# A change to a kernel

A Trainium2 kernel in raw Bass. Each change is traced through the code before it is run; then its result is given, and at the end why.

## The inputs

From the reference program:

~~~python
kernel_name = 'mk_vit_tower_d2_tok_img1024_r4_12b890'
~~~

The reference program's inputs, by name, type and shape:

~~~text
x: float32 [64, 3, 96, 96]
L0_tok_W: float32 [256, 768]
L0_tok_b: float32 [256]
L0_tok_cls_token: float32 [1, 1, 256]
L0_tok_pos_enc: float32 [1, 37, 256]
L0_attn_Wqkv: float32 [256, 768]
L0_attn_bqkv: float32 [768]
L0_attn_Wout: float32 [256, 256]
L0_attn_bout: float32 [256]
L0_attn_rel_emb: float32 [257, 16]
L0_ffn_sg: float32 [704, 256]
L0_ffn_su: float32 [704, 256]
L0_ffn_sd: float32 [256, 704]
L0_ffn_rg: float32 [7, 704, 256]
L0_ffn_ru: float32 [7, 704, 256]
L0_ffn_rd: float32 [7, 256, 704]
L0_ffn_wr: float32 [7, 256]
L0_ffn_rb: float32 [7]
L1_attn_Wq: float32 [256, 256]
L1_attn_Wk: float32 [256, 256]
L1_attn_Wv: float32 [256, 256]
L1_attn_Wo: float32 [256, 256]
L1_attn_bo: float32 [256]
L1_ffn_w_gate: int32 [768, 256]
L1_ffn_w_up: int32 [768, 256]
L1_ffn_w_down: int32 [256, 768]
~~~

## The kernel

This version passes the check below. Parts that the changes do not touch are left out, as marked.

~~~python
from collections import namedtuple
from contextlib import ExitStack
import concourse.bass as bass
import numpy as np
from concourse import mybir
ALU = mybir.AluOpType
ACT = mybir.ActivationFunctionType
# ... lines 8 to 13 stand in the diff
T = (SIDE // PATCH) ** 2 + 1
D = 256
DK = D // P
PK = CHANNELS * PATCH * PATCH // P
EK = PK + 1
ADDED = T + 2
TOKENS = IMAGES * T
GI = 8
GROUPS = IMAGES // GI
N = GI * T
PAIRS = GI // 2
W2 = 2 * T
PITCH = 64
NPAD = (GI - 1) * T + PITCH
HEADS = 16
HD = D // HEADS
HG = P // HD
HP = HEADS // 2
EXPERTS = 7
I0, I1 = 704, 768
SCALE1 = 1.0 / 127.0
EPS = 1e-5
BIG = 3.0e38
XW = D + 1
REGION = TOKENS + P
TILES = (2 * TOKENS + EXPERTS * (P - 1)) // P
SPARE = TILES - 2 * TOKENS // P
KT_MAX = -(-TOKENS // P)
# ... lines 42 to 47 stand in the diff
def vit_kernel(nc, xT, onehot, embW, embAdd, consts, qkv0, qkvb0, wo0, wob0, bias0, qkv1, wo1, wob1,
               gu0, dn0, ew, rT, rb, gu1, dn1, xs, ys, out):
    with ExitStack() as ctx:
        def sb(name, shape, dt=F32):
            return ctx.enter_context(nc.sbuf_tensor(name, shape, dt))
        def sem(name):
            return ctx.enter_context(nc.semaphore(name))
        ps = ctx.enter_context(nc.psum_tensor("ps", [P, 8, 512], F32))
        h = sb("h", [P, DK, TOKENS])
        cst = sb("cst", [P, CONST.width])
        ident, mean_w, ones = CONST.of(cst, "ident"), CONST.of(cst, "mean"), CONST.of(cst, "ones")
        before = CONST.of(cst, "before")[0:W2]
        headmask, prio = CONST.of(cst, "headmask"), CONST.of(cst, "prio")
# ... lines 61 to 101 stand in the diff
        cen = sb("cen", [P, DK, N])
        squ = sb("squ", [P, DK, N])
        lnv = sb("lnv", [P, N])
        rsd = sb("rsd", [P, N])
        xn = [sb(f"xn{b}", [P, DK, N]) for b in range(2)]
        vts = sb("vts", [P, PAIRS * 2 * XW])
        VT = vts[:, 0:DK * GI * 2 * PITCH].rearrange("p (c i a k) -> p c i a k", c=DK, i=GI, a=2)
# ... lines 109 to 111 left out
        Vb = [sb(f"Vb{b}", [P, 2, HP, 2 * HD]) for b in range(2)]
        mx = [sb(f"mx{b}", [P, HEADS]) for b in range(2)]
        sm = [sb(f"sm{b}", [P, HEADS]) for b in range(2)]
        rs = [sb(f"rs{b}", [P, HEADS]) for b in range(2)]
        shared = sb("shared", [P, EW])
        gu0_w = shared[:, 0:DK * 2 * I0].rearrange("p (c n) -> p c n", c=DK)
        dn0_w = shared[:, DK * 2 * I0:EW].rearrange("p (j n) -> p j n", j=6)
# ... lines 119 to 126 left out
        Hd = [sb(f"Hd{b}", [P, N]) for b in range(2)]
# ... lines 128 to 134 left out
        slots_f = sb("slots_f", [W2, 2, GROUPS, PAIRS])
        slots = sb("slots", [W2, 2, GROUPS, PAIRS], U32)
        slot_g = [sb(f"slot_g{b}", [W2, 2, PAIRS], U32) for b in range(2)]
        ends = sb("ends", [1, EXPERTS], I32)
        zero_x = sb("zero_x", [P, XW])
        table = sb("table", [1, 2, TILES], I32)
# ... lines 141 to 162 stand in the diff
        LOOPED = (GROUPS - 2) // 2
        def over_tiles(eng, step):
# ... lines 165 to 175 left out
        def over_body(eng, l, step):
            first, body, last = ORDERS[l]
# ... lines 178 to 183 left out
        def _(sp):
# ... lines 185 to 203 left out
            sp.wait_ge(s_scat, 128 * GROUPS)
            sp.wait_ge(s_pad, 16 * EXPERTS)
            sp.wait_ge(s_junk, 16 * SPARE)
            sp.wait_ge(s_table, 1)
            def load(t, b):
                row = sp.value_load(table[0:1, 1, bass.ds(t, 1)], min_val=0, max_val=ROWS - P)
                sp.dma_start(xt[b][:], xs[bass.ds(row, P), :]).then_inc(s_xt[b], 16)
            load(0, 0)
            load(1, 1)
            with sp.Fori(0, (TILES - 3) // 2) as i:
                for b in range(2):
                    sp.wait_ge(E.hd, FREE + 4 * i + 2 * b + 2)
                    load(2 * i + b + 2, b)
# ... lines 217 to 224 stand in the diff
                sp.wait_ge(F[1].y, FREE + 2 * g + 2)
                sp.dma_start(out[:, :, group(g)], h[:, :, group(g)]).then_inc(s_out, 16)
            sp.wait_ge(s_out, 16 * GROUPS)
        @block.gpsimd
        def _(pool):
            def km(a, l, n, p, b):
                pool.wait_ge(a.S_mm, n + 1)
                for c in range(DK):
                    src = KT[:, c, p * W2:(p + 1) * W2].unsqueeze(1).to_broadcast([P, HG, W2])
                    ins = pool.tensor_tensor(Km[p % 2][:, c], src, headmask.unsqueeze(2).to_broadcast([P, HG, W2]),
                                             ALU.mult)
                ins.then_inc(a.km, 1)
            def norm(s, g, b):
# ... lines 238 to 248 stand in the diff
                first, body, last = ORDERS[l]
                def step(g, b, X, more):
                    km(a, l, 4 * g + 2, 2, b)
                    km(a, l, 4 * g + 3, 3, b)
                    if more:
# ... lines 254 to 259 stand in the diff
                more = l == 1
                step(0, 0, first, more)
                with pool.Fori(0, (GROUPS - 4) // 2) as i:
                    for k in (1, 2):
                        step(2 * i + k, k % 2, body, more)
                step(GROUPS - 3, 1, body, more)
                step(GROUPS - 2, 0, body, False)
                step(GROUPS - 1, 1, last, False)
            def scatter(s, g, b):
                pool.wait_ge(s.r, RCHAIN * (g + 1))
                pool.wait_ge(s.rowA, FREE + g + 1)
                pool.wait_ge(s.rowB, FREE + g + 1)
                pool.sem_inc(s_turn, 1)
                for p in range(PAIRS):
                    for k in range(2):
                        pool.indirect_dma_start(xs, bass.IndirectOffsetOnAxis(slot[b][:, k, p:p + 1], 0),
                                                rows_x[b][:, p, k, :], None).then_inc(s_scat, 16)
# ... lines 277 to 289 stand in the diff
                over_groups(pool, step)
            def stores():
                pool.sem_inc(E.stored, FREE)
                def store(t, b):
# ... lines 294 to 296 left out
                    pool.sem_inc(E.stored, 1)
# ... lines 298 to 314 left out
            pool.memset(zero_t[:], 0.0).then_inc(s_zero, 1)
            pool.memset(QT[:, :, N:], 0.0).then_inc(s_zero, 1)
            pool.memset(vts[:], 0.0).then_inc(s_zero, 1)
            for b in range(2):
                pool.memset(Pr[b], 0.0).then_inc(s_zero, 1)
                pool.memset(Vb[b][:], 0.0).then_inc(s_zero, 1)
                pool.memset(On[b], 0.0).then_inc(s_zero, 1)
            pool.memset(bias[0][:], 0.0).then_inc(s_zero, 1)
            pool.memset(bias[1][:], 0.0).then_inc(s_zero, 1)
            pool.wait_ge(s_bias, 32)
            for l in range(2):
                for q in (0, PITCH):
                    tab = bias[l][q:q + T]
# ... lines 328 to 338 stand in the diff
            gather(1, 1)
            attention(1)
            ffn(1)
# ... lines 342 to 349 stand in the diff
            act.dma_start(r_w[:], rT).then_inc(s_rw, 16)
            act.dma_start(r_b[:], rb).then_inc(s_rw, 16)
            act.dma_start(gu0_w, gu0).then_inc(s_shw, 16)
            act.dma_start(dn0_w, dn0).then_inc(s_shw, 16)
            act.wait_ge(s_zero, 13)
            for q in (0, PITCH):
                act.dma_start(bias[0][q:q + T], bias0).then_inc(s_bias, 16)
            act.sem_inc(emb_cp, FREE)
            with act.Fori(0, GROUPS // 2) as i:
                for b in range(2):
                    g = 2 * i + b
                    act.wait_ge(emb_mm, FREE + g + 1)
                    act.activation(h[:, :, group(g)], ps[:, 2 * b:2 * b + 2, 0:N], ACT.Copy).then_inc(emb_cp, 1)
            def squares(s, g):
                act.wait_ge(s.cen, FREE + g + 1)
                act.activation(squ[:], cen[:], ACT.Square).then_inc(s.squ, 1)
            def deviation(s, g, bk):
                act.wait_ge(s.var_mm, g + 1)
# ... lines 368 to 377 stand in the diff
                    if k < 2 * DK:
                        dst, src = (QT, KT)[k // DK][:, k % DK, 0:N], ps[:, bk, 0:N]
                    else:
                        dst = VT[:, k % DK, :, :, 0:T]
                        src = ps[:, bk, 0:N].rearrange("p (i t) -> p i t", t=T).unsqueeze(2).to_broadcast([P, GI, 2, T])
                    act.activation(dst, src, ACT.Identity,
                                   bias=qkv_b[:, k:k + 1] if l == 0 else zero_t[:]).then_inc(a.proj, 1)
                def exps(n, p):
                    act.wait_ge(a.sc, FREE + n + 1)
                    act.wait_ge(a.PT_mm, n + 1)
                    act.wait_ge(a.sum, n + 1)
                    act.activation(Pr[p % 2][:, :, 0:T], Sc[p % 2], ACT.Exp).then_inc(a.ex, 1)
                def probs_t(n, p):
                    act.wait_ge(a.PT_mm, FREE + n + 1)
                    act.wait_ge(a.O_mm, n + 1)
                    src = ps[:, 4:6, :].rearrange("p b (h i q) -> p (b h) i q", h=HP // 2, i=2)[:, :, :, 0:T]
                    act.activation(PTs[p % 2], src, ACT.Copy).then_inc(a.PTs, 1)
# ... lines 395 to 402 stand in the diff
                    for half in range(2):
                        rows = slice(half * PITCH, half * PITCH + PITCH)
                        cols = slice(half * HD, half * HD + HD)
                        src = ps[rows, bk, :].rearrange("p (r w) -> p r w", w=2 * HD)[:, :, cols]
                        dst = Vb[p % 2][rows].rearrange("p i h w -> p (i h) w")[:, :, cols]
                        ins = act.activation(dst, src, ACT.Copy)
# ... lines 409 to 419 stand in the diff
                exps(0, 0)
                def step(g, b, X, turn):
                    n = 4 * g
                    values(n + 1, 1, X.bank("V1"))
# ... lines 424 to 429 left out
                    values(n + 2, 2, X.bank("V2"))
                    probs_t(n + 1, 1)
                    if not X.last:
# ... lines 433 to 443 stand in the diff
                            project(g + 1, 1 - b, k, X.bank(f"proj{k}"))
                    probs_t(n + 3, 3)
                    if not X.last:
                        for k in (4, 5):
                            project(g + 1, 1 - b, k, X.bank(f"proj{k}"))
                    out_t(n + 2, 2, X.bank("OT2"))
                    if not X.last:
                        values(n + 4, 0, X.bank("V0n"))
# ... lines 452 to 493 stand in the diff
                s = E
                for buf_free in (s.ht,):
                    act.sem_inc(buf_free, FREE)
                def gate(t, half):
                    act.wait_ge(s.gu_mm, 2 * t + half + 1)
                    act.activation(Sgt[:, half * IH:(half + 1) * IH], ps[:, half, 0:IH], ACT.Silu).then_inc(s.sg, 1)
                def hidden_t(t):
# ... lines 501 to 503 left out
                    act.activation(HTs[0:I0 - 5 * P, 5], ps[0:I0 - 5 * P, 5, P:2 * P], ACT.Copy).then_inc(s.ht, 1)
# ... lines 505 to 518 left out
        def _(dve):
            def centre(s, g, bk):
                dve.wait_ge(s.mean_mm, g + 1)
                dve.tensor_tensor(cen[:], h[:, :, group(g)], ps[:, bk, 0:N].unsqueeze(1).to_broadcast([P, DK, N]),
# ... lines 523 to 529 stand in the diff
                    dve.wait_ge(a.S_mm, FREE + n + 1)
                    dve.wait_ge(a.ex, n + 1)
                    src = ps[:, 2 * b:2 * b + 2, :].rearrange("p b (h k) -> p (b h) k", k=PITCH)[:, :, 0:T]
                    dve.scalar_tensor_tensor(out=Sb[b], in0=src, scalar=HD ** -0.5, in1=bias[l][:],
                                             op0=ALU.mult, op1=ALU.add).then_inc(a.sb, 1)
                    dve.wait_ge(a.sb, FREE + n + 1)
                    dve.tensor_reduce(mx[b][:], Sb[b], AX_X, ALU.max).then_inc(a.mx, 1)
                    dve.wait_ge(a.mx, FREE + n + 1)
                    dve.tensor_tensor(Sc[b], Sb[b], mx[b][:].unsqueeze(2).to_broadcast([P, HEADS, T]),
                                      ALU.subtract).then_inc(a.sc, 1)
                def sums(n, p):
                    b = p % 2
                    dve.wait_ge(a.ex, FREE + n + 1)
                    dve.tensor_reduce(sm[b][:], Pr[b][:, :, 0:T], AX_X, ALU.add).then_inc(a.sum, 1)
                    dve.wait_ge(a.sum, FREE + n + 1)
                    dve.reciprocal(rs[b][:], sm[b][:]).then_inc(a.rs, 1)
                def normalise(n, p, bk):
                    b = p % 2
                    dve.wait_ge(a.O_mm, FREE + n + 1)
                    dve.wait_ge(a.rs, FREE + n + 1)
                    dve.wait_ge(a.OT_mm, n + 1)
                    for i in range(2):
                        r = slice(i * PITCH, i * PITCH + T)
                        ins = dve.tensor_tensor(On[b][r].rearrange("p (h d) -> p h d", d=HD),
# ... lines 554 to 559 stand in the diff
                    dve.scalar_tensor_tensor(out=hm, in0=ps[:, bk, 0:N], scalar=out_b[l][:, m:m + 1], in1=hm,
                                             op0=ALU.add, op1=ALU.add).then_inc(a.res, 1)
                def add_routed(g, c, bk):
# ... lines 563 to 568 stand in the diff
                    add_routed(0, 1, 7)
                centre(a, 0, 6)
                softmax_in(0, 0)
                def step(g, b, X, turn):
                    n = 4 * g
                    if l == 1 and not X.last:
                        add_routed(g + 1, 0, X.bank("comb0"))
                        add_routed(g + 1, 1, X.bank("comb1"))
# ... lines 577 to 582 stand in the diff
                    normalise(n, 0, X.bank("O0"))
                    softmax_in(n + 2, 2)
                    if not X.first:
# ... lines 586 to 613 stand in the diff
                def t(i):
                    return rt[R, i].rearrange("p (a e) -> p a e", e=EXPERTS)
                def c(i):
                    return rt[R, i, 0:PAIRS]
                def wide(i):
                    return c(i).unsqueeze(2).to_broadcast([W2, PAIRS, EXPERTS])
                def linker(base):
                    done[0] = 0
                    def link(ins):
                        ins.then_inc(s.r, 1)
                        done[0] += 1
                        dve.wait_ge(s.r, base + done[0])
# ... lines 626 to 665 left out
                def table_of_tiles():
# ... lines 667 to 681 left out
                    used, tri = cut(at_a, 0, EXPERTS, KT_MAX), cut(at_a, 136, EXPERTS, EXPERTS)
# ... lines 683 to 705 left out
                    at = slots_f[:].rearrange("p k g a -> p (k g a)")
# ... lines 707 to 713 left out
                    dve.tensor_tensor(slots[:].rearrange("p k g a -> p (k g a)"), at_b[R, 0:n], at, ALU.add)\
                        .then_inc(C.slots, 1)
                    yield
                def add_y(g):
                    dve.wait_ge(s.dn_mm, FREE + 6 * g + 6)
                    for m in range(DK):
                        hm = h[:, m, group(g)]
                        dve.tensor_tensor(hm, hm, ps[:, 4 + m, 0:N], ALU.add).then_inc(s.y, 1)
                centre(s, 0, 6)
# ... lines 723 to 729 stand in the diff
                        if l == 0 and last and j < TABLE_PIECES:
                            next(pieces)
# ... lines 732 to 737 left out
            def routed():
                s = E
                for buf_free in (s.xt, s.hd, s.y):
                    dve.sem_inc(buf_free, FREE)
# ... lines 742 to 744 left out
                def gate(t, b, half):
                    dve.wait_ge(s.sg, 2 * t + half + 1)
                    cols = slice(half * IH, (half + 1) * IH)
# ... lines 748 to 774 left out
            dve.wait_ge(s_tab, 4)
# ... lines 776 to 778 left out
            dve.wait_ge(A[0].res, FREE + 2 * GROUPS)
            ffn(0)
            routed()
            dve.wait_ge(F[0].y, FREE + 2 * GROUPS)
            attention(1)
            dve.wait_ge(A[1].res, FREE + 2 * GROUPS)
            ffn(1)
        @block.tensor
# ... lines 787 to 792 stand in the diff
                for b in range(2):
                    g = 2 * i + b
                    pe.wait_ge(s_x[b], 16 * i + 16)
                    pe.wait_ge(emb_cp, g + 1)
                    for m in range(DK):
                        o = ps[:, 2 * b + m, 0:N]
                        cols = slice(m * P, m * P + P)
# ... lines 800 to 814 left out
            def attention(l):
# ... lines 816 to 818 left out
                def read_out(name, g):
# ... lines 820 to 823 left out
                    elif kind == "O":
                        pe.wait_ge(a.On, FREE + n + 1)
                    elif kind == "OT":
                        pe.wait_ge(a.OTs, FREE + n + 1)
                    elif kind == "comb":
                        pe.wait_ge(C.h, 2 * (g + 1) + k + 1)
                    elif kind == "mean":
                        pe.wait_ge(a.cen, FREE + g + 2)
                    elif kind == "var":
                        pe.wait_ge(a.lnv, FREE + g + 2)
                    elif kind == "proj":
                        pe.wait_ge(a.proj, FREE + 6 * (g + 1) + k + 1)
# ... lines 836 to 844 stand in the diff
                    pe.wait_ge(a.sb, n + 1)
                    for c in range(DK):
                        for i in range(2):
                            o = ps[i * PITCH:(i + 1) * PITCH, 2 * (p % 2) + c, :].rearrange("p (h k) -> p h k", k=PITCH)
                            q0 = (2 * p + i) * T
                            ins = mm(o[:, :, 0:T], QT[:, c, q0:q0 + PITCH], Km[p % 2][:, c, :, i * T:(i + 1) * T])
                    ins.then_inc(a.S_mm, 1)
                def values(n, p, b, bk):
                    for i in range(2):
                        for c in range(DK):
                            src = VT[:, c, 2 * p + i].rearrange("p a k -> p (a k)")
# ... lines 856 to 864 left out
                def outputs(n, p, bk):
                    pe.wait_ge(a.PTs, FREE + n + 1)
                    pe.wait_ge(a.Vb, FREE + n + 1)
# ... lines 868 to 872 left out
                def outputs_t(n, p, bk):
                    pe.wait_ge(a.On, FREE + n + 1)
                    for c in range(DK):
                        ins = pe.transpose(ps[:, bk, c * P:(c + 1) * P], On[p % 2][:, c * P:(c + 1) * P], ident)
                    ins.then_inc(a.OT_mm, 1)
# ... lines 878 to 884 stand in the diff
                    for p in range(PAIRS):
                        for k in range(2):
                            ins = mm(ps[:, bk, p * W2:(p + 1) * W2], yg[b][:, p, k, c * P:(c + 1) * P],
                                     ident[0:W2, 0:W2], k == 0, k == 1)
                    ins.then_inc((C.mm0, C.mm1)[c], 1)
                if l == 1:
                    pe.sem_inc(C.mm0, FREE)
                    pe.sem_inc(C.mm1, FREE)
                    for c in range(DK):
                        routed_out(0, 0, 0, c, 6 + c)
# ... lines 895 to 900 stand in the diff
                    elif k == 1:
                        pe.wait_ge(a.lnv, FREE + 1)
                    else:
                        pe.wait_ge(a.proj, FREE + k - 1)
                    project(0, 0, k, 6 + k % 2)
                scores(0, 0, 0)
                pe.wait_ge(a.proj, FREE + 6)
                values(0, 0, 0, 7)
                def step(g, b, X, turn):
                    n = 4 * g
                    def at(name, do, *args):
# ... lines 912 to 955 left out
                    if not X.last:
                        scores(n + 4, 0, 1 - b)
                        pe.wait_ge(a.proj, FREE + 6 * g + 12)
                        at("V0n", values, n + 4, 0, 1 - b)
                    else:
                        at("O3", outputs, n + 3, 3)
                        at("OT3", outputs_t, n + 3, 3)
# ... lines 963 to 988 stand in the diff
                        pe.wait_ge(s.xn, FREE + g + 1)
                        pe.wait_ge(s.cen, FREE + g + 1)
                        for p in range(PAIRS):
                            for c in range(DK):
                                ins = mm(ps[0:W2, 6, p * EXPERTS:(p + 1) * EXPERTS], xn[b][:, c, p * W2:(p + 1) * W2],
                                         r_w[:, c], c == 0, c == DK - 1)
                        ins.then_inc(s.lg_mm, 1)
# ... lines 996 to 1003 left out
                def counts(g):
                    if l == 0:
# ... lines 1006 to 1015 left out
                        ins.then_inc(s.cnt_mm, 1)
                mean(s, 0, 6)
                variance(s, 0, 7)
                logits(0, 0)
                if l == 0:
# ... lines 1021 to 1031 stand in the diff
                            pe.wait_ge(s.rowA, FREE + g + 1)
                            token_rows(g, b, 1)
                        if j == 2 and not last:
                            if l == 0:
                                pe.wait_ge(s.r, RCHAIN * (g + 1))
                            mean(s, g + 1, 6)
                        if j == 4 and not last:
                            if l == 0:
# ... lines 1040 to 1052 stand in the diff
                def tile_in(t, b, turn):
                    pe.wait_ge(s_xt[b], 16 * turn + 16)
                    pe.wait_ge(s.xt, FREE + t)
# ... lines 1056 to 1058 left out
                def gate_up_half(t, b, half, w):
                    pe.wait_ge(s.xt, FREE + t + 1)
                    pe.wait_ge(s.hd, FREE + 2 * t + half - 1)
                    for u in range(2):
                        for c in range(DK):
                            at = c * 2 * I0 + u * I0 + half * IH
# ... lines 1065 to 1105 left out
            pe.wait_ge(s_attw, 16 * 5)
            pe.wait_ge(s_zero, 13)
            pe.wait_ge(emb_cp, FREE + GROUPS)
            attention(0)
# ... lines 1110 to 1127 stand in the diff
class Packed:
    def __init__(self, **widths):
        self.at, self.width = {}, 0
        for name, w in widths.items():
            self.at[name] = (self.width, w)
# ... lines 1133 to 1138 left out
class Turn:
# ... lines 1140 to 1142 left out
        self.first, self.last = last_two[0] is None, "out0" in self.order
    @staticmethod
    def parts(name):
# ... lines 1146 to 1149 left out
    def bank(self, name):
        return 6 + self.order.index(name) % 2
# ... lines 1152 to 1157 left out
ORDERS = [(Turn(merge + _FIRST, (None, "V0n")), Turn(merge + _BODY, ("OT2", "V0n")), Turn(_LAST, ("OT2", "V0n")))
          for merge in ("", "comb0 comb1 ")]
_INS = "xT onehot embW embAdd consts qkv0 qkvb0 wo0 wob0 bias0 qkv1 wo1 wob1 gu0 dn0 ew rT rb gu1 dn1".split()
def kernel(**inputs):
# ... lines 1162 to 1165 left out
    def rows(w):
        return w.reshape(-1, P, w.shape[1]).transpose(1, 0, 2)
    def cols(b):
# ... lines 1169 to 1174 left out
    at = np.arange(N)
# ... lines 1176 to 1190 left out
    def gate_up(g, u):
        parts = [w[a:a + P] for a in range(0, g.shape[0], P) for w in (g, u)]
        return rows(np.concatenate(parts, axis=0).T)
    def down(d):
        w = d.T
        pad = -w.shape[0] % P
        return rows(np.concatenate([w, np.zeros((pad, D), w.dtype)], axis=0))
# ... lines 1198 to 1226 left out
    args = [nc.dram_tensor(k, a.shape, mybir.dt.from_np(a.dtype), kind="ExternalInput").ap() for k, a in arrays.items()]
# ... lines 1228 to 1234 left out
~~~

## The check

Each version is built for the chip and then run in the instruction-level simulator with its race detector on. The run must end, and the outputs must be finite and agree with the reference within bounds. A version can fail by a data race, a semaphore race, a deadlock, NaN or inf, wrong values, a read of memory that it has not written, or a refusal by the build. The simulator fills memory that was never written with NaN and refuses most reads of bytes that still belong to an earlier tile.

## Change 1, to the kernel above

~~~diff
--- before.py
+++ after.py
@@ -8,6 +8,7 @@
 F32 = mybir.dt.float32
 I32 = mybir.dt.int32
 U32 = mybir.dt.uint32
+F32R = mybir.dt.float32r
 AX_X = mybir.AxisListType.X
 P = 128
 IMAGES, CHANNELS, SIDE, PATCH = 64, 3, 96, 16
@@ -42,6 +43,7 @@
 ROWS = EXPERTS * REGION + SPARE * P
 EW = DK * 2 * I0 + 6 * D
 IH = I0 // 2
+ALL = slice(None)
 FREE = 2
 def hidden_chunks(width):
     return [min(P, width - a) for a in range(0, width, P)]
@@ -61,41 +63,42 @@
         region0 = CONST.of(cst, "region0")
         eps_t = sb("eps_t", [P, 1])
         zero_t = sb("zero_t", [P, 1])
+        arena_at = -(-nc.sbuf_base // 32) * 32
         arena = sb("arena", [P, EXPERTS * EW])
         used = [0]
-        def carve(*shape, rows=P, dt=F32):
-            n = int(np.prod(shape))
-            flat = arena[0:rows, used[0]:used[0] + n]
-            used[0] += n
+        def carve(name, *shape, rows=P, dt=F32):
+            t = nc.alloc_sbuf_tensor_at(name, [rows, *shape], dt, offset=arena_at + 4 * used[0])
+            used[0] += -(-int(np.prod(shape)) // 8) * 8
             assert used[0] <= EXPERTS * EW
-            flat = flat if dt == F32 else flat.bitcast(dt)
-            names = "abcd"[:len(shape)]
-            return flat.rearrange(f"p ({' '.join(names)}) -> p {' '.join(names)}",
-                                  **{k: w for k, w in zip(names[1:], shape[1:])})
-        KT = carve(DK, N)
-        Km = [carve(DK, HG, W2) for b in range(2)]
-        Sb = [carve(HEADS, T) for b in range(2)]
+            return t[:]
+        def halves(name, *shape):
+            return [carve(f"{name}_{part}", *shape, dt=F32R) for part in ("hi", "lo")]
+        KT = carve("KT", DK, N)
+        Km = [carve(f"Km{b}", DK, HG, W2) for b in range(2)]
+        Sb = [carve(f"Sb{b}", HEADS, T) for b in range(2)]
         Sc = Sb
-        PTs = [carve(HP, 2, T) for b in range(2)]
-        OTs = carve(DK, N)
-        QT = carve(DK, NPAD)
-        On = [carve(D) for b in range(2)]
+        PTs = [carve(f"PTs{b}", HP, 2, T) for b in range(2)]
+        OTs = halves("OTs", DK, N)
+        xa = halves("xa", DK, N)
+        QT = carve("QT", DK, NPAD)
+        On = [carve(f"On{b}", D) for b in range(2)]
+        qkv_w, out_w = carve("qkv_w", DK, 3 * D), carve("out_w", DK, D)
+        qkv_p, out_p = halves("qkv_p", DK, 3 * D), halves("out_p", DK, D)
         both = used[0]
-        emb_w = carve(PK, D)
-        emb_a = carve(D, rows=ADDED)
-        one_s = carve(N, rows=ADDED)
-        x_in = carve(2, PK, N)
-        qkv_w, out_w = [carve(DK, 3 * D)], [carve(DK, D)]
+        emb_w = carve("emb_w", PK, D)
+        emb_a = carve("emb_a", D, rows=ADDED)
+        one_s = carve("one_s", N, rows=ADDED)
+        x_in = carve("x_in", 2, PK, N)
         used[0] = both
-        qkv_w.append(carve(DK, 3 * D))
-        out_w.append(carve(DK, D))
-        gu1_at = used[0]
-        gu1_i = carve(DK, 2 * I1, dt=I32)
-        dn1_i = carve(6, D, dt=I32)
-        used[0] = gu1_at
-        gu1_w = carve(DK, 2 * I1)
-        dn1_w = carve(6, D)
-        yg = [carve(PAIRS, 2, D, rows=W2) for b in range(2)]
+        gu1_i = carve("gu1_i", DK, 2 * I1, dt=I32)
+        dn1_i = carve("dn1_i", 6, D, dt=I32)
+        merge = used[0]
+        yg = [carve(f"yg{b}", PAIRS, 2, D, rows=W2) for b in range(2)]
+        used[0] = merge
+        gu1_p, dn1_p = halves("gu1_p", DK, 2 * I1), halves("dn1_p", 6, D)
+        used[0] = 0
+        xf1 = [halves(f"xf1_{b}", DK, N) for b in range(2)]
+        Hf1 = [halves(f"Hf1_{b}", N) for b in range(2)]
         qkv_b = sb("qkv_b", [P, 3 * DK])
         out_b = [sb(f"out_b{l}", [P, DK]) for l in range(2)]
         bias = [sb(f"bias{l}", [P, HEADS, T]) for l in range(2)]
@@ -141,22 +144,24 @@
         s_cst, s_embw, s_out = sem("s_cst"), sem("s_embw"), sem("s_out")
         s_x = [sem("s_x0"), sem("s_x1")]
         s_attw, s_bias, s_rw, s_w1 = sem("s_attw"), sem("s_bias"), sem("s_rw"), sem("s_w1")
-        s_shw, s_exw, s_attw1 = sem("s_shw"), sem("s_exw"), sem("s_attw1")
+        s_shw, s_exw = sem("s_shw"), sem("s_exw")
         s_scat, s_junk, s_pad, s_table, s_t = sem("s_scat"), sem("s_junk"), sem("s_pad"), sem("s_table"), sem("s_t")
         s_ends = sem("s_ends")
+        s_upper, s_lower = sem("s_upper"), sem("s_lower")
         s_xt, s_yt = [sem("s_xt0"), sem("s_xt1")], sem("s_yt")
         s_turn = sem("s_turn")
         s_gat = [sem("s_gat0"), sem("s_gat1")]
-        s_zero, s_tab, s_deq = sem("s_zero"), sem("s_tab"), sem("s_deq")
+        s_zero, s_tab = sem("s_zero"), sem("s_tab")
         emb_mm, emb_cp = sem("emb_mm"), sem("emb_cp")
         def group(g, w=N):
             return bass.ds(g * N, w)
         def counted(names, prefix):
             return namedtuple("Semaphores", names)(*[sem(prefix + n) for n in names.split()])
         A = [counted("mean_mm var_mm proj_mm S_mm PT_mm V_mm O_mm OT_mm out_mm "
-                     "cen squ lnv rsd xn proj km sb mx sc ex sum rs PTs Vb On OTs res", f"a{l}_") for l in range(2)]
-        F = [counted("mean_mm var_mm lg_mm cnt_mm rowA_mm rowB_mm gu_mm dn_mm cen squ lnv rsd xn sent lg rowA rowB "
-                     "sg hd y r r_ex", f"f{l}_") for l in range(2)]
+                     "cen squ lnv rsd xn xh xl proj km sb mx sc ex sum rs PTs Vb On OTh OTs res", f"a{l}_") for l in range(2)]
+        ffn_sems = "mean_mm var_mm gu_mm dn_mm cen squ lnv rsd xn xh xl sg hd hh hl y"
+        routing_sems = " lg_mm cnt_mm rowA_mm rowB_mm sent lg rowA rowB r r_ex"
+        F = [counted(ffn_sems + routing_sems, "f0_"), counted(ffn_sems, "f1_")]
         E = counted("xt_mm gu_mm ht_mm y_mm xt sg hd ht y stored", "e_")
         C = counted("mm0 mm1 slots slot h", "c_")
         block = ctx.enter_context(nc.Block())
@@ -217,8 +222,8 @@
             sp.wait_ge(E.hd, FREE + 2 * TILES - 4)
             load(TILES - 1, 0)
             sp.wait_ge(E.y_mm, TILES)
-            sp.dma_start(qkv_w[1], qkv1).then_inc(s_attw1, 16)
-            sp.dma_start(out_w[1], wo1).then_inc(s_attw1, 16)
+            sp.dma_start(qkv_w, qkv1).then_inc(s_attw, 16)
+            sp.dma_start(out_w, wo1).then_inc(s_attw, 16)
             sp.dma_start(gu1_i, gu1).then_inc(s_w1, 16)
             sp.dma_start(dn1_i, dn1).then_inc(s_w1, 16)
             with sp.Fori(0, GROUPS) as g:
@@ -238,11 +243,18 @@
                 pool.wait_ge(s.rsd, FREE + g + 1)
                 pool.tensor_tensor(xn[b][:], cen[:], rsd[:].unsqueeze(1).to_broadcast([P, DK, N]),
                                    ALU.mult).then_inc(s.xn, 1)
+            def lower_x(s, g, b, x):
+                pool.wait_ge(s.xh, g + 1)
+                pool.tensor_tensor(x[1], xn[b][:], x[0].bitcast(F32), ALU.subtract).then_inc(s.xl, 1)
             def attention(l):
                 a = A[l]
+                pool.wait_ge(s_upper, 2 * l + 2)
+                pool.tensor_tensor(qkv_p[1], qkv_w, qkv_p[0].bitcast(F32), ALU.subtract).then_inc(s_lower, 1)
+                pool.tensor_tensor(out_p[1], out_w, out_p[0].bitcast(F32), ALU.subtract).then_inc(s_lower, 1)
                 pool.sem_inc(a.xn, FREE)
                 pool.sem_inc(a.km, FREE)
                 norm(a, 0, 0)
+                lower_x(a, 0, 0, xa)
                 pool.wait_ge(a.proj, FREE + 4)
                 km(a, l, 0, 0, 0)
                 km(a, l, 1, 1, 0)
@@ -254,6 +266,7 @@
                         gather(g + 2, b)
                     if not X.last:
                         norm(a, g + 1, 1 - b)
+                        lower_x(a, g + 1, 1 - b, xa)
                         pool.wait_ge(a.proj, FREE + 6 * g + 10)
                         km(a, l, 4 * g + 4, 0, 1 - b)
                         km(a, l, 4 * g + 5, 1, 1 - b)
@@ -277,13 +290,18 @@
             def ffn(l):
                 s = F[l]
                 pool.sem_inc(s.xn, FREE)
-                pool.sem_inc(s.sent, FREE)
+                if l == 0:
+                    pool.sem_inc(s.sent, FREE)
                 norm(s, 0, 0)
+                if l == 1:
+                    lower_x(s, 0, 0, xf1[0])
                 def step(g, b, last):
                     if l == 0:
                         scatter(s, g, b)
                     if not last:
                         norm(s, g + 1, 1 - b)
+                        if l == 1:
+                            lower_x(s, g + 1, 1 - b, xf1[1 - b])
                     if l == 0:
                         pool.wait_ge(s_scat, 128 * (g + 1))
                         pool.sem_inc(s.sent, 1)
@@ -328,11 +346,15 @@
                     pool.affine_select(out=tab, in_=tab, compare_op=ALU.is_ge, fill=-BIG, base=0,
                                        pattern=[[0, HEADS], [-1, T]], channel_multiplier=1).then_inc(s_tab, 1)
             pool.wait_ge(s_cst, 16)
+            pool.wait_ge(s_tab, 4)
             attention(0)
             ffn(0)
             pool.memset(prs[:], 0.0)
             pool.memset(vts[:], 0.0)
             stores()
+            pool.memset(QT[:, :, N:], 0.0)
+            for b in range(2):
+                pool.memset(On[b], 0.0)
             pool.sem_inc(C.slot, FREE)
             pool.wait_ge(C.slots, 1)
             gather(0, 0)
@@ -342,8 +364,8 @@
         @block.scalar
         def _(act):
             act.dma_start(cst[:], consts).then_inc(s_cst, 16)
-            act.dma_start(qkv_w[0], qkv0).then_inc(s_attw, 16)
-            act.dma_start(out_w[0], wo0).then_inc(s_attw, 16)
+            act.dma_start(qkv_w, qkv0).then_inc(s_attw, 16)
+            act.dma_start(out_w, wo0).then_inc(s_attw, 16)
             for l, ob in enumerate((wob0, wob1)):
                 act.dma_start(out_b[l][:], ob).then_inc(s_attw, 16)
             act.dma_start(qkv_b[:], qkvb0).then_inc(s_attw, 16)
@@ -368,10 +390,16 @@
                 act.activation(lnv[:], ps[:, bk, 0:N], ACT.Ln, bias=eps_t[:]).then_inc(s.lnv, 1)
                 act.wait_ge(s.lnv, FREE + g + 1)
                 act.activation(rsd[:], lnv[:], ACT.Exp, bias=zero_t[:], scale=-0.5).then_inc(s.rsd, 1)
+            def upper_x(s, g, b, x):
+                act.wait_ge(s.xn, FREE + g + 1)
+                act.activation(x[0], xn[b][:], ACT.Copy).then_inc(s.xh, 1)
             def attention(l):
                 a = A[l]
                 act.preload_act_table_set("natural_log_exp_and_others")
-                for buf_free in (a.squ, a.lnv, a.rsd, a.proj, a.ex, a.PTs, a.Vb, a.OTs):
+                act.wait_ge(s_attw, 16 * (5, 7)[l])
+                act.activation(qkv_p[0], qkv_w, ACT.Copy).then_inc(s_upper, 1)
+                act.activation(out_p[0], out_w, ACT.Copy).then_inc(s_upper, 1)
+                for buf_free in (a.squ, a.lnv, a.rsd, a.proj, a.ex, a.PTs, a.Vb):
                     act.sem_inc(buf_free, FREE)
                 def project(g, b, k, bk):
                     act.wait_ge(a.proj_mm, 6 * g + k + 1)
@@ -395,8 +423,8 @@
                 def out_t(n, p, bk):
                     act.wait_ge(a.OT_mm, FREE + n + 1)
                     src = ps[:, bk, 0:DK * P].rearrange("p (c i q) -> p c i q", c=DK, i=2)[:, :, :, 0:T]
-                    dst = OTs[:, :, p * W2:(p + 1) * W2].rearrange("p c (i q) -> p c i q", i=2)
-                    act.activation(dst, src, ACT.Copy).then_inc(a.OTs, 1)
+                    dst = OTs[0][:, :, p * W2:(p + 1) * W2].rearrange("p c (i q) -> p c i q", i=2)
+                    act.activation(dst, src, ACT.Copy).then_inc(a.OTh, 1)
                 def values(n, p, bk):
                     act.wait_ge(a.V_mm, n + 1)
                     act.wait_ge(a.O_mm, n + 1)
@@ -409,11 +437,13 @@
                     ins.then_inc(a.Vb, 1)
                 def dequantise():
                     act.wait_ge(s_w1, 32)
-                    act.activation(gu1_w, gu1_i, ACT.Copy, scale=SCALE1).then_inc(s_deq, 1)
-                    act.activation(dn1_w, dn1_i, ACT.Copy, scale=SCALE1).then_inc(s_deq, 1)
+                    act.wait_ge(C.h, 2 * GROUPS)
+                    act.activation(gu1_p[0], gu1_i, ACT.Copy, scale=SCALE1).then_inc(s_upper, 1)
+                    act.activation(dn1_p[0], dn1_i, ACT.Copy, scale=SCALE1).then_inc(s_upper, 1)
                 first, body, last = ORDERS[l]
                 squares(a, 0)
                 deviation(a, 0, 7)
+                upper_x(a, 0, 0, xa)
                 for k in range(6):
                     project(0, 0, k, 6 + k % 2)
                 values(0, 0, 7)
@@ -433,11 +463,13 @@
                         deviation(a, g + 1, X.bank("var"))
                     exps(n + 2, 2)
                     out_t(n, 0, X.bank("OT0"))
+                    if not X.last:
+                        upper_x(a, g + 1, 1 - b, xa)
                     values(n + 3, 3, X.bank("V3"))
                     probs_t(n + 2, 2)
                     exps(n + 3, 3)
                     out_t(n + 1, 1, X.bank("OT1"))
-                    if l == 1 and X.first:
+                    if l == 1 and X.last:
                         dequantise()
                     if not X.last:
                         for k in range(4):
@@ -452,42 +484,53 @@
                         exps(n + 4, 0)
                 over_body(act, l, step)
                 out_t(4 * GROUPS - 1, 3, last.bank("OT3"))
-            def silus(s, g, rows):
+            def upper_hidden(s, n, j, r):
+                act.wait_ge(s.hd, FREE + n + 1)
+                act.wait_ge(s.dn_mm, n + 1)
+                act.activation(Hf1[j % 2][0][0:r], Hd[j % 2][0:r], ACT.Copy).then_inc(s.hh, 1)
+            def silus(s, g, rows, halved):
                 for j, r in enumerate(rows):
                     act.wait_ge(s.gu_mm, len(rows) * g + j + 1)
                     act.wait_ge(s.hd, len(rows) * g + j + 1)
                     act.activation(Sg[j % 2][0:r], ps[0:r, 2 * (j % 2), 0:N], ACT.Silu).then_inc(s.sg, 1)
+                    if halved:
+                        upper_hidden(s, len(rows) * g + j, j, r)
                     yield j
             def ffn(l):
                 s = F[l]
-                for buf_free in (s.squ, s.lnv, s.rsd, s.rowA, s.rowB):
+                for buf_free in (s.squ, s.lnv, s.rsd) + ((s.rowA, s.rowB) if l == 0 else ()):
                     act.sem_inc(buf_free, FREE)
                 def r_exp(g):
                     if l == 0:
                         act.wait_ge(s.r, RCHAIN * g + 10)
                         act.activation(rt[0:W2, 9, 0:PAIRS], rt[0:W2, 8, 0:PAIRS], ACT.Exp).then_inc(s.r_ex, 1)
-                def rows(g, b, half, mm_done, done):
+                def rows(g, b, half):
                     if l == 0:
+                        mm_done, done = (s.rowA_mm, s.rowB_mm)[half], (s.rowA, s.rowB)[half]
                         act.wait_ge(mm_done, g + 1)
                         src = ps[0:W2, 7, :].rearrange("p (a d) -> p a d", a=2).unsqueeze(2).to_broadcast([W2, 2, 2, D])
                         act.activation(rows_x[b][:, 2 * half:2 * half + 2, :, 0:D], src, ACT.Copy).then_inc(done, 1)
                 squares(s, 0)
                 deviation(s, 0, 7)
-                rows(0, 0, 0, s.rowA_mm, s.rowA)
+                if l == 1:
+                    upper_x(s, 0, 0, xf1[0])
+                rows(0, 0, 0)
                 r_exp(0)
                 def step(g, b, last):
-                    for j in silus(s, g, hidden_chunks((I0, I1)[l])):
+                    for j in silus(s, g, hidden_chunks((I0, I1)[l]), l == 1):
                         if j == 0:
-                            rows(g, b, 1, s.rowB_mm, s.rowB)
+                            rows(g, b, 1)
                         if j == 2 and not last:
                             squares(s, g + 1)
                         if j == 4 and not last:
                             act.preload_act_table_set("natural_log_exp_and_others")
                             deviation(s, g + 1, 7)
                     if not last:
+                        if l == 1:
+                            upper_x(s, g + 1, 1 - b, xf1[1 - b])
                         if l == 0:
                             act.wait_ge(s.sent, g + 2)
-                        rows(g + 1, 1 - b, 0, s.rowA_mm, s.rowA)
+                        rows(g + 1, 1 - b, 0)
                         r_exp(g + 1)
                 over_groups(act, step)
             def routed():
@@ -523,7 +566,7 @@
                                   ALU.subtract).then_inc(s.cen, 1)
             def attention(l):
                 a = A[l]
-                for buf_free in (a.cen, a.sb, a.mx, a.sc, a.sum, a.rs, a.On, a.res):
+                for buf_free in (a.cen, a.sb, a.mx, a.sc, a.sum, a.rs, a.On, a.OTs, a.res):
                     dve.sem_inc(buf_free, FREE)
                 def softmax_in(n, p):
                     b = p % 2
@@ -554,6 +597,12 @@
                                                 ps[r, bk, 0:D].rearrange("p (h d) -> p h d", d=HD),
                                                 rs[b][r].unsqueeze(2).to_broadcast([T, HEADS, HD]), ALU.mult)
                     ins.then_inc(a.On, 1)
+                def lower_out(n, p, bk):
+                    dve.wait_ge(a.OTh, n + 1)
+                    cols = slice(p * W2, (p + 1) * W2)
+                    src = ps[:, bk, 0:DK * P].rearrange("p (c i q) -> p c i q", c=DK, i=2)[:, :, :, 0:T]
+                    upper, lower = [t[:, :, cols].rearrange("p c (i q) -> p c i q", i=2) for t in OTs]
+                    dve.tensor_tensor(lower, src, upper.bitcast(F32), ALU.subtract).then_inc(a.OTs, 1)
                 def residual(g, m, bk):
                     dve.wait_ge(a.out_mm, 2 * g + m + 1)
                     hm = h[:, m, group(g)]
@@ -563,6 +612,11 @@
                     dve.wait_ge((C.mm0, C.mm1)[c], FREE + g + 1)
                     hc = h[:, c, group(g)]
                     dve.tensor_tensor(hc, hc, ps[:, bk, 0:N], ALU.add).then_inc(C.h, 1)
+                def lower_weights():
+                    for k, (w, parts) in enumerate(((gu1_i, gu1_p), (dn1_i, dn1_p))):
+                        dve.wait_ge(s_upper, 5 + k)
+                        dve.scalar_tensor_tensor(out=parts[1], in0=w, scalar=SCALE1, in1=parts[0].bitcast(F32),
+                                                 op0=ALU.mult, op1=ALU.subtract).then_inc(s_lower, 1)
                 first, body, last = ORDERS[l]
                 if l == 1:
                     add_routed(0, 0, 6)
@@ -577,6 +631,8 @@
                     if not X.first:
                         normalise(n - 1, 3, X.bank("O3p"))
                     softmax_in(n + 1, 1)
+                    if not X.first:
+                        lower_out(n - 1, 3, X.bank("OT3p"))
                     if not X.last:
                         centre(a, g + 1, X.bank("mean"))
                     sums(n, 0)
@@ -586,28 +642,40 @@
                         residual(g - 1, 0, X.bank("out0p"))
                         residual(g - 1, 1, X.bank("out1p"))
                     sums(n + 1, 1)
+                    lower_out(n, 0, X.bank("OT0"))
                     normalise(n + 1, 1, X.bank("O1"))
                     softmax_in(n + 3, 3)
+                    if l == 1 and X.last:
+                        lower_weights()
+                    lower_out(n + 1, 1, X.bank("OT1"))
                     sums(n + 2, 2)
                     normalise(n + 2, 2, X.bank("O2"))
                     sums(n + 3, 3)
+                    lower_out(n + 2, 2, X.bank("OT2"))
                     if not X.last:
                         softmax_in(n + 4, 0)
                 over_body(dve, l, step)
                 normalise(4 * GROUPS - 1, 3, last.bank("O3"))
+                lower_out(4 * GROUPS - 1, 3, last.bank("OT3"))
                 residual(GROUPS - 1, 0, last.bank("out0"))
                 residual(GROUPS - 1, 1, last.bank("out1"))
-            def gates(s, g, rows):
+            def gates(s, g, rows, halved):
                 for j, r in enumerate(rows):
                     n = len(rows) * g + j
                     dve.wait_ge(s.sg, n + 1)
                     dve.wait_ge(s.dn_mm, n + 1)
                     up = ps[0:P, 2 * (j % 2) + 1, 0:N] if r == P else ps[r:2 * r, 2 * (j % 2), 0:N]
+                    if halved:
+                        dve.wait_ge(s.hl, n + 1)
                     dve.tensor_tensor(Hd[j % 2][0:r], Sg[j % 2][0:r], up, ALU.mult).then_inc(s.hd, 1)
+                    if halved:
+                        dve.wait_ge(s.hh, n + 1)
+                        upper, lower = [t[0:r] for t in Hf1[j % 2]]
+                        dve.tensor_tensor(lower, Hd[j % 2][0:r], upper.bitcast(F32), ALU.subtract).then_inc(s.hl, 1)
                     yield j
             def ffn(l):
                 s = F[l]
-                for buf_free in (s.cen, s.hd, s.y, s.lg):
+                for buf_free in (s.cen, s.hd, s.hl, s.y) + ((s.lg,) if l == 0 else ()):
                     dve.sem_inc(buf_free, FREE)
                 R = slice(0, W2)
                 done = [0]
@@ -723,7 +791,7 @@
                 if l == 0:
                     route(0, 0)
                 def step(g, b, last):
-                    for j in gates(s, g, hidden_chunks((I0, I1)[l])):
+                    for j in gates(s, g, hidden_chunks((I0, I1)[l]), l == 1):
                         if l == 0 and j == 0:
                             slots_of(g, b)
                             pieces = table_of_tiles()
@@ -787,6 +855,12 @@
         def _(pe):
             def mm(out_, lhsT, rhs, start=True, stop=True):
                 return pe.matmul(out_, lhsT, rhs, start=start, stop=stop)
+            def mm3(out_, w, x, start=True, stop=True):
+                pe.matmul(out_, w[1], x[0], start=start, stop=False)
+                pe.matmul(out_, w[0], x[1], start=False, stop=False)
+                return pe.matmul(out_, w[0], x[0], start=False, stop=stop)
+            def part(pair, *at):
+                return [t[at] for t in pair]
             pe.sem_inc(emb_mm, FREE)
             pe.wait_ge(s_embw, 48)
             with pe.Fori(0, GROUPS // 2) as i:
@@ -836,9 +910,10 @@
                     elif kind == "out":
                         pe.wait_ge(a.res, FREE + 2 * (g + later) + k + 1)
                 def project(g, b, k, bk):
-                    pe.wait_ge(a.xn, FREE + g + 1)
+                    pe.wait_ge(a.xl, g + 1)
                     for c in range(DK):
-                        ins = mm(ps[:, bk, 0:N], qkv_w[l][:, c, k * P:(k + 1) * P], xn[b][:, c], c == 0, c == DK - 1)
+                        ins = mm3(ps[:, bk, 0:N], part(qkv_p, ALL, c, slice(k * P, (k + 1) * P)), part(xa, ALL, c),
+                                  c == 0, c == DK - 1)
                     ins.then_inc(a.proj_mm, 1)
                 def scores(n, p, b):
                     pe.wait_ge(a.km, FREE + n + 1)
@@ -878,7 +953,8 @@
                 def out_proj(g, m, bk):
                     pe.wait_ge(a.OTs, FREE + 4 * g + 4)
                     for c in range(DK):
-                        ins = mm(ps[:, bk, 0:N], out_w[l][:, c, m * P:(m + 1) * P], OTs[:, c], c == 0, c == DK - 1)
+                        ins = mm3(ps[:, bk, 0:N], part(out_p, ALL, c, slice(m * P, (m + 1) * P)), part(OTs, ALL, c),
+                                  c == 0, c == DK - 1)
                     ins.then_inc(a.out_mm, 1)
                 def routed_out(g, b, turn, c, bk):
                     pe.wait_ge(s_gat[b], 128 * turn + 128)
@@ -895,6 +971,7 @@
                     pe.wait_ge(C.h, 2)
                 mean(a, 0, 6)
                 variance(a, 0, 7)
+                pe.wait_ge(s_lower, 2 * l + 2)
                 for k in range(6):
                     if k == 0:
                         pe.wait_ge(a.cen, FREE + 1)
@@ -963,26 +1040,34 @@
                         at("out0", out_proj, g, 0)
                         at("out1", out_proj, g, 1)
                 over_body(pe, l, step)
-            def gate_up(s, g, j, rows, w, x):
+            def gate_up(s, g, j, rows, product, w, x):
                 nj = len(rows)
                 pe.wait_ge(s.hd, nj * g + j + 1)
                 for half in range(2 if rows[j] == P else 1):
                     c0 = (2 * j + half) * P
                     for c in range(DK):
-                        ins = mm(ps[:, 2 * (j % 2) + half, 0:N], w[:, c, c0:c0 + P], x(c), c == 0, c == DK - 1)
+                        ins = product(ps[:, 2 * (j % 2) + half, 0:N], w(c, slice(c0, c0 + P)), x(c), c == 0, c == DK - 1)
                 ins.then_inc(s.gu_mm, 1)
-            def down(s, g, j, rows, w):
+            def down(s, g, j, rows, product, w, hidden):
                 nj, r = len(rows), rows[j]
-                pe.wait_ge(s.hd, FREE + nj * g + j + 1)
+                pe.wait_ge(s.hl if product is mm3 else s.hd, FREE + nj * g + j + 1)
                 if j == 0:
                     pe.wait_ge(s.y, FREE + 2 * g)
                 for m in range(DK):
-                    ins = pe.matmul(ps[:, 4 + m, 0:N], w[0:r, j, m * P:(m + 1) * P], Hd[j % 2][0:r],
-                                    start=(j == 0), stop=(j == nj - 1))
+                    ins = product(ps[:, 4 + m, 0:N], w(slice(0, r), j, slice(m * P, (m + 1) * P)), hidden(j % 2, slice(0, r)),
+                                  start=(j == 0), stop=(j == nj - 1))
                 ins.then_inc(s.dn_mm, 1)
-            def ffn(l, w_gu, w_dn):
+            def ffn(l):
                 s = F[l]
                 rows = hidden_chunks((I0, I1)[l])
+                if l == 0:
+                    product = mm
+                    w_gu, w_dn = (lambda c, cols: gu0_w[:, c, cols]), (lambda r, j, cols: dn0_w[r, j, cols])
+                    x_of, hidden = (lambda b, c: xn[b][:, c]), (lambda b, r: Hd[b][r])
+                else:
+                    product = mm3
+                    w_gu, w_dn = (lambda c, cols: part(gu1_p, ALL, c, cols)), (lambda r, j, cols: part(dn1_p, r, j, cols))
+                    x_of, hidden = (lambda b, c: part(xf1[b], ALL, c)), (lambda b, r: part(Hf1[b], r))
                 pe.sem_inc(s.dn_mm, FREE)
                 def logits(g, b):
                     if l == 0:
@@ -1021,11 +1106,14 @@
                     pe.wait_ge(s.lnv, FREE + 1)
                 token_rows(0, 0, 0)
                 def step(g, b, last):
-                    x = lambda c: xn[b][:, c]
-                    pe.wait_ge(s.xn, FREE + g + 1)
+                    x = lambda c: x_of(b, c)
+                    if l == 0:
+                        pe.wait_ge(s.xn, FREE + g + 1)
+                    else:
+                        pe.wait_ge(s.xl, g + 1)
                     nj = len(rows)
                     for j in range(nj):
-                        gate_up(s, g, j, rows, w_gu, x)
+                        gate_up(s, g, j, rows, product, w_gu, x)
                         if j == 1 and l == 0:
                             pe.wait_ge(s.lg, FREE + g + 1)
                             counts(g)
@@ -1040,13 +1128,13 @@
                                 pe.wait_ge(s.rowB, FREE + g + 1)
                             variance(s, g + 1, 7)
                         if j:
-                            down(s, g, j - 1, rows, w_dn)
+                            down(s, g, j - 1, rows, product, w_dn, hidden)
                         if j == nj - 1 and not last:
                             logits(g + 1, 1 - b)
                             if l == 0:
                                 pe.wait_ge(s.lnv, FREE + g + 2)
                             token_rows(g + 1, 1 - b, 0)
-                    down(s, g, nj - 1, rows, w_dn)
+                    down(s, g, nj - 1, rows, product, w_dn, hidden)
                 over_groups(pe, step)
             def routed():
                 s = E
@@ -1110,18 +1198,17 @@
             pe.wait_ge(A[0].res, FREE + 2 * GROUPS)
             pe.wait_ge(s_shw, 32)
             pe.wait_ge(s_rw, 32)
-            ffn(0, gu0_w, dn0_w)
+            ffn(0)
             pe.wait_ge(F[0].y, FREE + 2 * GROUPS)
             pe.wait_ge(F[0].rowB, FREE + GROUPS)
             pe.wait_ge(s_table, 1)
             pe.wait_ge(s_exw, 16 * EXPERTS)
             routed()
             pe.wait_ge(E.y, FREE + TILES)
-            pe.wait_ge(s_attw1, 32)
             attention(1)
             pe.wait_ge(A[1].res, FREE + 2 * GROUPS)
-            pe.wait_ge(s_deq, 2)
-            ffn(1, gu1_w, dn1_w)
+            pe.wait_ge(s_lower, 6)
+            ffn(1)
 ROUTE = 18
 RCHAIN = ROUTE + 8
 TABLE_PIECES = 4
~~~

### Trace

**1. The hunks.**
- The header adds `F32R` and `ALL`.
- `carve` now makes named tensors at `arena_at + 4*used[0]`. New fp32r pairs are `OTs`, `xa`, `qkv_p`, `out_p`, `gu1_p`, `dn1_p`, `xf1` and `Hf1`. One `qkv_w`/`out_w` serves both layers.
- Semaphores: `s_upper`, `s_lower`, `xh`, `xl`, `OTh`, `hh` and `hl` arrive; `s_attw1` and `s_deq` go; `F[1]` loses its routing names.
- SP: layer 1 weights count on `s_attw`.
- Pool: `lower_x`, the weight lower halves, a wait on `s_tab`, and re-zeroing of `QT` pad and `On`.
- ACT: upper halves of weights, x, OTs and hidden; `dequantise` moves to the last step.
- DVE: `lower_out`, `lower_weights` and lower hidden; it takes over `a.OTs`.
- PE: `mm3` in project, out_proj and ffn(1), with waits on `xl`, `hl` and `s_lower`.

**2. Space inside the arena.** T=37, N=296, W2=74 and EW=4352, so the arena holds 30464 words.
- KT ends at 592, Km at 2960, Sb at 4144, PTs at 5328, OTs at 6512, xa at 7696, QT (646 rounded to 648) at 8344, On at 8856, qkv_w at 10392, out_w at 10904, qkv_p at 13976, out_p at 15000.
- The integer weights end at 19608, `yg` at 23704, and `gu1_p`+`dn1_p` at 28824, which is below 30464.
- The embedding buffers start at 15000, so the layer 0 splits do not touch them.
- `xf1` and `Hf1` take words 0 to 3552, over KT, Km and part of Sb.

**3. Does ffn(1) overwrite live attention data at words 0 to 3552?** `upper_x` waits for `s.xn`. That follows PE's mean and variance for F[1], which follow `pe.wait_ge(A[1].res, FREE + 2 * GROUPS)`. Every KT, Km and Sb reader precedes that residual.

**4. Weights.**
- Layer 0: five DMAs give 80, and ACT waits `16 * 5`. Layer 1: SP adds two DMAs to reach 112, and ACT waits `16 * 7`.
- Could the later increments satisfy the wait for 80? SP issues them after `sp.wait_ge(E.y_mm, TILES)`, far behind attention(0), so they cannot.
- `s_upper` goes 2, 4, 6, all from ACT. Pool waits 2 and 4; DVE waits 5 and 6.
- `s_lower` goes 2 and 4 from Pool, then 6 from DVE. DVE's pair comes in the last step, behind PE work that needed 4. PE waits 2, 4 and 6, so no wait has two possible sources.

**5. `yg` against `gu1_p`.** Both begin at 19608. `dequantise` waits `C.h >= 2 * GROUPS`. `add_routed(g + 1, ...)` runs in every non-last step, so group GROUPS-1 is added in step GROUPS-2. Each `C.h` follows PE's reads of `yg`, which follow the gather. DVE's lower half waits for `s_upper`, which carries that order. In the last step ACT cannot be stuck here.

**6. `lower_weights` against ACT.** Could DVE at `s_upper >= 5` block ACT before `dequantise`? ACT needs `exps(n+3)` first: scores from `softmax_in(n + 3, 3)`, and `a.sum >= n+4`, which `sums(n+1)` reaches (2 + n + 2). It also needs `out_t(n+1)`, fed by `normalise(n+1)`. All three stand before `lower_weights` on DVE, so ACT arrives.

**7. OTs and its PSUM bank.** `out_t` reads the bank and raises `OTh`; DVE waits `OTh >= n+1` before reading the same bank. PE reuses it only after `a.OTs >= FREE+n+1`, now raised by DVE. The ACT and DVE reads are serialised, which matters because the Trainium skill's PSUM page says even two reads of one bank and quadrant collide. Overwriting OTs in the next group follows `OT_mm`; whether out1p precedes OT0 in PE's issue order rests on lines left out, but DVE handles `residual(g - 1, 1)` before `lower_out(n, 0)`.

**8. Does any `lower_out` stall DVE in a cycle?**
- OT3p: ACT's earlier items need the prior step's sums and `softmax_in(n+1)`, which precede it.
- OT0: ACT must pass `deviation(g+1)` and `exps(n+2)`. Centre, `sums(n)` and `softmax_in(n+2)` all precede it.
- OT1: `exps(n+3)` needs `softmax_in(n+3)` and `sums(n+1)`; both precede it.
- OT2: ACT passes the projections, which need `xl(g+1)`, thus `xh` and `xn`. DVE's part, the centre, is long past.
- The bank order strings are not printed, so PE's exact interleaving cannot be closed completely; nothing printed contradicts it.

**9. `xa` and `xn` reuse.** In step g, ACT's `upper_x(g+1)` waits `xn(g+1)`, behind `var_mm(g+1)`, which PE issues after project(g). The TensorE page states that matmuls complete in program order. Pool's `lower_x` follows `xh`, and `project(g)` waits `xl >= g+1` with no FREE offset: the first trip needs 1 and gets 1. Pool overwrites xn[b] two groups later, after its own wait on `xh`.

**10. Pool's order in a step.** `km(4g+2)` and `km(4g+3)` precede `norm(g+1)`, then `lower_x` waits for ACT. `km(4g+3)` needs `S_mm >= 4g+4`, which is scores(4g+1) with FREE; this needs nothing after ACT's `upper_x`. No cycle is present.

**11. Re-zeroing QT and On in layer 1.** The expert weights overlay words 7696 to 8856. Pool zeroes after `stores()`, whose wait lines are left out but which stores every tile's result. The readers on PE come behind Pool's later `km` and `xl` increments. Are memsets without increments finished by then? The Trainium skill warns that consecutive Pool instructions are no barrier between cores, but each core serves its own partitions in order and an increment joins all eight cores. Later waited-on Pool work thus covers these writes.

**12. ffn(1) handshake.** There are six chunks, so parity is stable.
- n=0: DVE waits `hl >= 1` (FREE=2), writes Hd, ACT waits `hd >= 3` and `dn_mm >= 1`, raises `hh`; DVE writes lower, `hl`=3; PE's down waits 3.
- n=2: DVE and ACT need `dn_mm >= 3`, meaning down(0), issued in PE's j=1 trip.
- At j=4, down(2) was issued at j=3. Squares at j=2 come after `upper_hidden(2)`, so DVE is free to centre.
- The last chunk follows the same rule.

The `F[1]` names that vanished appear in printed code under `l == 0`; helpers partly left out cannot be checked.

**13. Operands.** Both `mm3` operands are fp32r, with K=128, M=128 and N=296. Only the first product carries `start`, so the three sum in one group. Dropping lo·lo costs a negligible term. Pool touches SBUF only. `scalar_tensor_tensor` computes `w*SCALE1 - hi`, matching ACT's scaled copy. Semaphores total about 150.

**14. Weighing.** No fault follows from the printed lines. The riskiest new access is the second PSUM read in `lower_out`, closed by `dve.wait_ge(a.OTh, n + 1)` and by PE's wait on `a.OTs`. What remains open is the unseen bank order and the placed allocation. The forecast is that the version passes.

Verdict before the run: it passes the check (chance of passing: 75 in 100).

### Result

The version passed the check.

## Why change 1 passed

A near version read memory that it had not written, or went out of bounds:

~~~text
RuntimeError: Attempt to read data for sbuf tensor QT_60 (id: 22) accessed memory that's potentially conflicting with
  - arena (line 54, 
~~~

From that version to this one:

~~~diff
--- before.py
+++ after.py
@@ -353,4 +353,7 @@
             pool.memset(vts[:], 0.0)
             stores()
+            pool.memset(QT[:, :, N:], 0.0)
+            for b in range(2):
+                pool.memset(On[b], 0.0)
             pool.sem_inc(C.slot, FREE)
             pool.wait_ge(C.slots, 1)
~~~

The riskiest spot is the part of the carved buffers that layer 1 reads but does not itself write. `QT` has DK × NPAD = 2 × 323 words and starts at word 7696. ACT's projection fills only `[:, k % DK, 0:N]`, columns 0 to 295. `scores` reads `QT[:, c, q0:q0 + PITCH]`, which for the last image is columns 259 to 322. So columns 296 to 322 need another writer.

Pool zeroes them at the start, but the expert weights of the `arena` tensor overlay those bytes before layer 1. `carve` now makes `QT` a tensor of its own, so the read falls on bytes still owned by `arena`. The near version's message names this pair, `QT_60` against `arena`, and it lacks only the re-zeroing.

`pool.memset(QT[:, :, N:], 0.0)` after `stores()` takes the pad back. `pool.memset(On[b], 0.0)` does likely the same for `On`: `normalise` writes rows 0 to 36 and 64 to 100 while `outputs_t` transposes all 128. The near run stopped at `QT` and shows nothing of `On`.

The deciding rule, given by the check and the message, is ownership of bytes. Before the change both were views of `arena` itself, so the read never crossed tensors.

On a chip. No chip run of this version is shown, and a pass in the simulator leaves that open.

The trace in hindsight. The forecast was right. Step 11 decided it, but only in part: it checked that the re-zeroing is ordered before PE's reads, without stating that the 27 pad columns and the unwritten `On` rows are read in layer 1 and would otherwise belong to `arena`. It also did not treat DVE's later writes to `On`. Recounted: `QT` at 7696 to 8344, `On` to 8856, weight pairs to 28824 of 30464. Step 11 rested on left-out lines of `stores`, step 7 on left-out lines of PE, step 8 on unprinted bank orders. The pass settles the doubts about bank order and the placed allocation for the simulator only.

To carry over. When views of one buffer become separate tensors placed over it, list for each the elements that are read but not rewritten in each phase, such as padding columns and rows, and find the write that reclaims them after the overlay.
